# A change to a kernel

A Trainium2 kernel in raw Bass. Each change is traced through the code before it is run; then its result is given, and at the end why.

## The inputs

From the reference program:

~~~python
kernel_name = 'mk_gnn_preln_d1_gnn_r8_573406'
_drawn_inputs = setup_inputs
def setup_inputs(seed: int=0):
    np.random.seed(seed)
    _w = jnp.asarray
    def _rec_inputs():
        import jax
        import jax.numpy as jnp
        _gk = jax.random.key(seed)
        x = -0.000202 + 1 * jax.random.normal(jax.random.fold_in(_gk, 1), (6250, 128), jnp.float32)
        src = jax.random.randint(jax.random.fold_in(_gk, 2), (200000,), 0, 6250, jnp.int32)
        dst = jnp.minimum((6250 * jax.random.uniform(jax.random.fold_in(_gk, 3), (200000,)) ** 2.0).astype(jnp.int32), 49999)
        _o = jnp.argsort(dst, stable=True)
        src = src[_o]
        dst = dst[_o]
        edge_attr_128 = -5.16925e-05 + 1.00005 * jax.random.normal(jax.random.fold_in(_gk, 12), (200000, 128), jnp.float32)
        return (x, src, dst, edge_attr_128)
    x, src, dst, edge_attr_128 = _rec_inputs()
    def _L0_gnn_setup():
        import jax, jax.numpy as jnp
        import numpy as np
        C = 128
        N_NODES = 6250
        N_EDGES = 100000
        BN_EPS = 1e-05
        def batchnorm(h, w, b):
            mu = jnp.mean(h, axis=0)
            var = jnp.mean((h - mu) ** 2, axis=0)
            return (h - mu) * jax.lax.rsqrt(var + BN_EPS) * w + b
        key = jax.random.key(seed)
        ks = jax.random.split(key, 10)
        lim1 = 1.0 / np.sqrt(2 * C)
        lim2 = 1.0 / np.sqrt(2 * C)
        return {'x': jax.random.normal(ks[0], (N_NODES, C), dtype=jnp.float32), 'edge_index': jax.random.randint(ks[1], (2, N_EDGES), 0, N_NODES), 'edge_attr': jax.random.normal(ks[2], (N_EDGES, C), dtype=jnp.float32), 'u': jax.random.normal(ks[3], (256, C), dtype=jnp.float32), 'batch': jax.random.randint(ks[4], (N_NODES,), 0, 256), 'w1': jax.random.uniform(ks[5], (C, 2 * C), jnp.float32, -lim1, lim1), 'b1': jax.random.uniform(ks[6], (C,), jnp.float32, -lim1, lim1), 'bn1_w': jnp.ones((C,), jnp.float32), 'bn1_b': jnp.zeros((C,), jnp.float32), 'w2': jax.random.uniform(ks[7], (C, 2 * C), jnp.float32, -lim2, lim2), 'b2': jax.random.uniform(ks[8], (C,), jnp.float32, -lim2, lim2), 'bn2_w': jnp.ones((C,), jnp.float32), 'bn2_b': jnp.zeros((C,), jnp.float32)}
    _L0_gnn_all = _L0_gnn_setup()
    _L0_gnn_in = {k: v for k, v in _L0_gnn_all.items() if k in ('u', 'w1', 'b1', 'bn1_w', 'bn1_b', 'w2', 'b2', 'bn2_w', 'bn2_b')}
    del _L0_gnn_all
    return {'x': x, 'src': src, 'dst': dst, 'edge_attr_128': edge_attr_128, 'L0_gnn_u': _L0_gnn_in['u'], 'L0_gnn_w1': _L0_gnn_in['w1'], 'L0_gnn_b1': _L0_gnn_in['b1'], 'L0_gnn_bn1_w': _L0_gnn_in['bn1_w'], 'L0_gnn_bn1_b': _L0_gnn_in['bn1_b'], 'L0_gnn_w2': _L0_gnn_in['w2'], 'L0_gnn_b2': _L0_gnn_in['b2'], 'L0_gnn_bn2_w': _L0_gnn_in['bn2_w'], 'L0_gnn_bn2_b': _L0_gnn_in['bn2_b']}
def setup_inputs(seed=0):
    import zlib
    import numpy as np
    out = dict(_drawn_inputs(seed))
    spreads = {'L0_gnn_bn1_w': (1.0, 0.586),
     'L0_gnn_bn1_b': (0.0, 0.8),
     'L0_gnn_bn2_w': (1.0, 0.2),
     'L0_gnn_bn2_b': (0.0, 0.1)}
    factors = {'L0_gnn_b1': 8.0, 'L0_gnn_b2': 8.0}
    for name, (base, spread) in spreads.items():
        noise = np.random.default_rng([zlib.crc32(name.encode()), seed]).standard_normal(out[name].shape)
        drawn = base * np.exp(spread * noise) if base else spread * noise
        out[name] = jnp.asarray(drawn.astype(out[name].dtype))
    for name, factor in factors.items():
        out[name] = (out[name] * factor).astype(out[name].dtype)
    return out
~~~

## The kernel

This version passes the check below. Parts that the changes do not touch are left out, as marked.

~~~python
from contextlib import ExitStack
import concourse.bass as bass
from concourse import mybir
F32 = mybir.dt.float32
BF16 = mybir.dt.bfloat16
I32 = mybir.dt.int32
U32 = mybir.dt.uint32
ALU = mybir.AluOpType
ACT = mybir.ActivationFunctionType
AX_X = mybir.AxisListType.X
ds = bass.ds
P = 128
K = 4
GE = P * K
U = 12
H = 3
CU = U // H
EB = 6
NPS = 3
PU = U // 2
WIN = 48
HALF = 64
BANK = 512
LN_EPS = 1e-5
BN_EPS = 1e-5
LT = 7
def wait(eng, sem, value):
    if isinstance(value, int) and value <= 0:
        return
    eng.wait_ge(sem, value)
def norm(it, s, unroll):
    return it + s // unroll, s % unroll
def exists(it):
    return not (isinstance(it, int) and it < 0)
def gnn_kernel(nc, x, src, dst, edge_attr, w1, b1, bn1_w, bn1_b, w2, b2, bn2_w, bn2_b, out):
    N, C = x.shape
    E = edge_attr.shape[0]
    assert C == P
    NT = -(-N // P)
    NP = NT * P
    N_LAST = N - (NT - 1) * P
    LTURNS = NT // LT
    assert LTURNS * LT == NT
    FULL = E // GE
    TURNS = FULL // U
    SHORT = FULL - TURNS * U
    assert TURNS >= 3 and SHORT == EB and FULL % H == 0
    TAIL_ROWS = (E - FULL * GE) // K
    assert 0 < TAIL_ROWS < P and FULL * GE + TAIL_ROWS * K == E
    GROUPS = FULL + 1
    BLK = -(-GROUPS // P)
    B_ROWS = FULL - (BLK - 1) * P
    TAIL_E = TAIL_ROWS * K
    TAIL = (TURNS, SHORT)
    CHUNKS = FULL // H
    SWIN = BANK
    NWIN = -(-N // SWIN)
    TABLE = max(NWIN * SWIN, N + WIN)
    PARTS = TURNS - 1
    COLS = -(-N // PARTS)
    assert PARTS <= P and PARTS * COLS <= TABLE and 2 * COLS <= GROUPS * K
    CH = BANK
    CHF = N // CH
# ... lines 64 to 66 left out
    CH_TAIL = N - CHF * CH
    assert CH_TAIL <= P
    p_dram = nc.dram_tensor("p_table", [NP, C], F32, kind="Internal").ap()
    z_dram = nc.dram_tensor("z_edges", [CHUNKS + 1, P, H * GE], F32, kind="Internal").ap()
    cnt_dram = nc.dram_tensor("counts", [PARTS * COLS], F32, kind="Internal").ap()
    inv_dram = nc.dram_tensor("inverse_counts", [PARTS * COLS], F32, kind="Internal").ap()
    base_dram = nc.dram_tensor("base_row_dram", [BLK * P], I32, kind="Internal").ap()
    with ExitStack() as ctx:
        def sb(name, shape, dt=F32):
            return ctx.enter_context(nc.sbuf_tensor(name, shape, dt))
        def sem(name):
            return ctx.enter_context(nc.semaphore(name))
        ps = ctx.enter_context(nc.psum_tensor("ps", [P, 8, BANK], F32))
# ... lines 80 to 84 left out
        iota = sb("iota", [P, SWIN])
# ... lines 86 to 99 left out
        IB = BLK * GE
# ... lines 101 to 120 left out
        hot_bf = sb("hot_bf", [P, NPS, K, WIN], BF16)
        one_hot = sb("one_hot", [P, NPS, 2, K, HALF])
        win_rows = sb("win_rows", [P, 2, C])
        stats = sb("stats", [P, GROUPS, 6])
        src_space = src_idx[:, :, :].rearrange("p g k -> p (g k)").bitcast(F32)
# ... lines 126 to 178 left out
        e_turned = sem("e_turned")
        eT_ready = sem("eT_ready")
        z_ready = sem("z_ready")
        z_counted = sem("z_counted")
        z_saved = sem("z_saved")
        bn_step = sem("bn_step")
        bn_root = sem("bn_root")
        bn1_ready = sem("bn1_ready")
        cnt_hot = sem("cnt_hot")
        cnt_ready = sem("cnt_ready")
        cnt_added = sem("cnt_added")
        counts_cleared = sem("counts_cleared")
        z_in = [sem(f"z_in{c}") for c in range(CU)]
        lin_ready = sem("lin_ready")
        lin_turned = sem("lin_turned")
        exp_ready = sem("exp_ready")
        elu_ready = sem("elu_ready")
        hot_cleared = sem("hot_cleared")
        hot_ready = sem("hot_ready")
        win_ready = sem("win_ready")
        rows_copied = sem("rows_copied")
        win_turned = sem("win_turned")
        win_added = sem("win_added")
        slow_in = sem("slow_in")
        slow_exp = sem("slow_exp")
        slow_lin = sem("slow_lin")
        slow_elu = sem("slow_elu")
        slow_turned = sem("slow_turned")
        slow_edges = sem("slow_edges")
        slow_dst = sem("slow_dst")
        slow_hot = sem("slow_hot")
        slow_win = sem("slow_win")
        slow_added = sem("slow_added")
        cnt_out = sem("cnt_out")
        cnt_in = sem("cnt_in")
        cnt_step = sem("cnt_step")
        inv_out = sem("inv_out")
# ... lines 216 to 218 left out
        y_ready = sem("y_ready")
        y_kept = sem("y_kept")
        y_counted = sem("y_counted")
        bn2_ready = sem("bn2_ready")
        yexp_ready = sem("yexp_ready")
        ylin_ready = sem("ylin_ready")
        yelu_ready = sem("yelu_ready")
        yelu_turned = sem("yelu_turned")
        res_ready = sem("res_ready")
        res_out = [sem(f"res_out{s}") for s in range(U3)]
        e_full = edge_attr[0:FULL * GE, :].rearrange("(g p k) c -> p g (k c)", p=P, k=K)
        e_tail = edge_attr[FULL * GE:E, :].rearrange("(p k) c -> p (k c)", k=K)
        out_full = out[0:CHF * CH, :].rearrange("(n t p) c -> p n t c", p=P, t=CH // P)
        def count(it, s):
            return it * U + s
        edge_bank = [ps[:, b, :] for b in range(NPS)]
        z_bank = [ps[:, NPS + b, :] for b in range(NPS)]
        win_bank = [ps[:, 6 + b, :] for b in range(2)]
        y_bank = [ps[:, b, :] for b in range(U3)]
        turn_bank = [ps[:, U3 + b, :] for b in range(U3)]
        def uses(it, s, depth):
            return it * (U // depth) + s // depth
        def edge_turns(eng, turn):
            turn(0, U)
            with eng.Fori(1, TURNS) as it:
                turn(it, U)
            turn(TURNS, SHORT)
        def node_turns(eng, turn, first=0, last=LTURNS):
            turn(first)
            with eng.Fori(first + 1, last) as it:
                turn(it)
        def load_indices(eng, raw_idx, ids, landed):
            b0 = (BLK - 1) * P * GE
            eng.dma_start(raw_idx[:, 0:BLK - 1, :], ids[0:b0].rearrange("(j g e) -> g j e", g=P, e=GE)).then_inc(landed, 16)
            eng.dma_start(raw_idx[0:B_ROWS, BLK - 1, :], ids[b0:FULL * GE].rearrange("(g e) -> g e", e=GE)).then_inc(landed, 16)
            eng.dma_start(raw_idx[B_ROWS:B_ROWS + 1, BLK - 1, 0:TAIL_E],
                          ids[FULL * GE:E].rearrange("(g e) -> g e", g=1)).then_inc(landed, 16)
            eng.dma_start(raw_idx[B_ROWS:B_ROWS + 1, BLK - 1, TAIL_E:GE],
                          ids[FULL * GE:FULL * GE + GE - TAIL_E].rearrange("(g e) -> g e", g=1)).then_inc(landed, 16)
        def node_chunks(eng, step):
            for s in range(U3):
                step(0, s, CH)
            with eng.Fori(1, TURNS3) as it:
                for s in range(U3):
                    step(it, s, CH)
            step(TURNS3, 0, CH_TAIL)
        block = ctx.enter_context(nc.Block())
        @block.sync
        def _(sp):
            def load_x(t0, t1, landed):
                sp.dma_start(x_sb[:, t0:t1, :], x[t0 * P:t1 * P, :].rearrange("(t p) c -> p t c", p=P)).then_inc(landed, 16)
# ... lines 270 to 282 left out
            def turn_a(it):
                sp.wait_ge(p_added, it + 1)
                sp.dma_start(p_view[:, ds(it, 1), :, :].rearrange("p n t c -> p (n t) c"),
                             p_st.rearrange("p (t c) -> p t c", c=C)).then_inc(p_out, 16)
# ... lines 287 to 289 left out
            def load_edges(it, c):
                n = count(it, c * H)
                half = c % 2
                wait(sp, e_turned, n - EB + H)
                sp.dma_start(e_buf[:, half * H:(half + 1) * H, :], e_full[:, ds(n, H), :]).then_inc(e_in[half], 16)
            def store_z(it, c):
                half = c % 2
                wait(sp, z_saved, count(it, c * H + H))
                sp.dma_start(z_dram[ds(it * CU + c, 1), :, :].rearrange("n p f -> (n p) f"),
                             z_buf[:, half * H:(half + 1) * H, :].rearrange("p a b -> p (a b)")).then_inc(z_out[half], 16)
            def turn_b(it, groups, base_step=False):
                for c in range(groups // H):
                    load_edges(it, c)
                    if base_step and c == 1:
                        sp.wait_ge(base_ready, 1)
                        sp.dma_start(base_dram.rearrange("(j g) -> g j", g=P), base_i[:, :], allow_slow_non_contiguous=True).then_inc(base_out, 16)
                        sp.wait_ge(base_out, 16)
                        sp.dma_start(base_row[:, :], base_dram.rearrange("(o g) -> o g", o=1)).then_inc(base_in, 16)
                    before, slot = norm(it, c - 2, CU)
                    if exists(before):
                        store_z(before, slot)
            turn_b(0, U, base_step=True)
            with sp.Fori(1, TURNS) as it:
# ... lines 313 to 315 left out
            sp.wait_ge(e_turned, FULL - H)
            sp.dma_start(e_buf[0:TAIL_ROWS, 0, :], e_tail).then_inc(e_in[0], 16)
            for c in range(n_tail - 2, n_tail):
                store_z(TURNS, c)
# ... lines 320 to 324 left out
            def all_z_stored():
                sp.wait_ge(z_out[0], 16 * (CHUNKS // 2 + 1))
                sp.wait_ge(z_out[1], 16 * (CHUNKS // 2))
            def load_z(it, c):
                if isinstance(it, int) and it == 0 and c == 2:
                    all_z_stored()
                    sp.wait_ge(z_counted, GROUPS)
                wait(sp, lin_ready, (it - 1) * PU + -(-(c * H + H) // 2))
                sp.dma_start(zi_buf[:, c * H:(c + 1) * H, :].rearrange("p a b -> p (a b)"),
                             z_dram[ds(it * CU + c, 1), :, :].rearrange("n p f -> (n p) f")).then_inc(z_in[c], 16)
            def invert_counts():
                sp.dma_start(cnt_dram.rearrange("(o n) -> o n", o=1), agg[0:1, 1, 0:PARTS * COLS]).then_inc(cnt_out, 16)
                sp.wait_ge(cnt_out, 16)
                sp.dma_start(cnt_part, cnt_dram.rearrange("(p n) -> p n", p=PARTS)).then_inc(cnt_in, 16)
                sp.wait_ge(cnt_step, 3)
                sp.dma_start(inv_dram.rearrange("(p n) -> p n", p=PARTS), inv_part).then_inc(inv_out, 16)
            def take_inverse(n):
                sp.dma_start(agg[:, 1, ds(n * COLS, COLS)], inv_dram[ds(n * COLS, COLS)].partition_broadcast(P)).then_inc(inv_in, 16)
            def turn_c(it, groups):
                for c in range(groups // H):
                    load_z(it, c)
                    if not isinstance(it, int) and c == 0:
                        sp.wait_ge(inv_out, 16)
                        take_inverse(it - 1)
                if isinstance(it, int) and it == 0:
                    sp.wait_ge(cnt_added, GROUPS + 1)
                    invert_counts()
            sp.wait_ge(flag_ready, 1)
            wide = sp.value_load(flag[0:1, 0:1], min_val=0, max_val=N)
            with sp.If(wide < WIN):
                edge_turns(sp, turn_c)
                sp.wait_ge(lin_ready, (TURNS - 1) * PU + -(-(SHORT + 1) // 2))
                sp.dma_start(zi_buf[:, SHORT, 0:TAIL_E], z_dram[CHUNKS, :, 0:TAIL_E]).then_inc(z_in[SHORT // H], 16)
            with sp.Else():
                all_z_stored()
# ... lines 360 to 371 left out
            def store_res(it, s):
                wait(sp, res_ready, it * U3 + s + 1)
                sp.dma_start(out_full[:, ds(it * U3 + s, 1), :, :].rearrange("p n t c -> p (n t) c"),
                             res_buf[:, s, :].rearrange("p (t c) -> p t c", c=C)).then_inc(res_out[s], 16)
# ... lines 376 to 384 left out
        def _(pool):
# ... lines 386 to 408 left out
            def take_indices(it, c, n):
                for s in range(c * H, c * H + H):
                    wait(pool, g_in[s], 16 * K * it)
                pool.tensor_copy(idx_now[:, c * H:c * H + n, :], src_idx[:, ds(count(it, c * H), n), :]).then_inc(idx_copied, 1)
            def gather(s, rows):
                for k in range(K):
                    pool.indirect_dma_start(
                        out=g_buf[0:rows, s, k * C:(k + 1) * C], out_offset=None,
                        in_=p_dram[:, :],
                        in_offset=bass.IndirectOffsetOnAxis(ap=idx_now[0:rows, s, k:k + 1].bitcast(U32), axis=0),
                    ).then_inc(g_in[s], 16)
            def turn_b(it, groups):
                for c in range(groups // H):
                    pool.wait_ge(idx_copied, it * CU + c + 1)
                    wait(pool, z_ready, count(it - 1, c * H + H))
                    if isinstance(it, int) and it == 0 and c == 1:
                        pool.wait_ge(idx_kept, BLK)
                    if isinstance(it, int) and it == TURNS and c == groups // H - 1:
                        take_indices(TURNS, c + 1, 1)
                    else:
                        take_indices(*norm(it, c + 1, CU), H)
                    for s in range(c * H, c * H + H):
                        gather(s, P)
# ... lines 432 to 435 left out
            pool.wait_ge(idx_copied, CHUNKS + 1)
            pool.wait_ge(z_ready, count(TURNS - 1, SHORT + 1))
            gather(SHORT, TAIL_ROWS)
            pool.wait_ge(bn_step, 1)
# ... lines 440 to 442 left out
            def line(it, q, groups, cols):
                m = it * PU + q
                for c in sorted({2 * q // H, (2 * q + groups - 1) // H}):
                    pool.wait_ge(z_in[c], 16 * (it + 1))
                wait(pool, lin_turned, m - NPS + 1)
            def line_now(it, q, groups, cols):
                f = q % NPS * 2
                pool.tensor_scalar(f_buf[:, f:f + 2, :].rearrange("p a b -> p (a b)")[:, 0:cols],
                                   zi_buf[:, 2 * q:2 * q + 2, :].rearrange("p a b -> p (a b)")[:, 0:cols],
                                   bn_k[:, 1:2], bn_k[:, 4:5], ALU.mult, ALU.add).then_inc(lin_ready, 1)
            def turn_c(it, groups):
                for q in range(groups // 2):
                    after, slot = norm(it, q + 2, PU)
                    following = (after, slot, 2, 2 * GE)
                    if isinstance(it, int) and it == TURNS and slot == SHORT // 2:
                        following = (TURNS, slot, 1, TAIL_E)
                    ends = isinstance(it, int) and it == TURNS and slot > SHORT // 2
                    if not ends:
                        line(*following)
                        line_now(*following)
# ... lines 463 to 477 left out
            def ratio(it, s, cols):
                n = it * U3 + s
                cs = ds(n * CH, cols)
                wait(pool, mean_ready, n - U3 + 1)
                pool.tensor_tensor(ratio_buf[:, s, 0:cols], agg[:, 0, cs], agg[:, 1, cs], ALU.mult).then_inc(ratio_ready, 1)
# ... lines 483 to 488 left out
        def _(pe):
            pe.wait_ge(consts_ready, 6)
            pe.wait_ge(w_in, 32)
            for i, w in enumerate((w1_sb, w2_sb)):
                for j in range(2):
                    last = pe.transpose(ps[:, 6, (2 * i + j) * C:(2 * i + j + 1) * C], w[:, j * C:(j + 1) * C], ident[:, :])
            last.then_inc(w_turned, 1)
            def turn_indices(what, ready, value, first):
                pe.wait_ge(ready, value)
                for n in range(first, first + BLK):
                    if n >= 2:
                        pe.wait_ge(idx_kept, n - 1)
                    for k in range(K):
                        last = pe.transpose(ps[:, 7 - n % 2, k * P:(k + 1) * P], what[:, n - first, k:GE:K], ident[:, :])
                    last.then_inc(idx_turned, 1)
            tr_bank = ps[:, 0:2, :].rearrange("p a b -> p (a b)")
            p_bank = ps[:, 2:4, :].rearrange("p a b -> p (a b)")
            pe.wait_ge(wT_ready, 2)
            def turn_a(it):
                wait(pe, hT_copied, it)
                for t in range(LT):
                    pe.wait_ge(h_ready, it * LT + t + 1)
                    last = pe.transpose(tr_bank[:, t * P:(t + 1) * P], h_st[:, t * P:(t + 1) * P], ident[:, :])
                last.then_inc(h_turned, 1)
                pe.wait_ge(hT_copied, it + 1)
                wait(pe, p_added, it)
                for t in range(LT):
                    last = pe.matmul(p_bank[:, t * P:(t + 1) * P], hT_st[:, t * P:(t + 1) * P], wT[:, 0, :], start=True, stop=True)
                last.then_inc(p_product, 1)
            node_turns(pe, turn_a)
            turn_indices(src_f, idx_float, 1, 0)
# ... lines 520 to 522 left out
            pe.wait_ge(idx_kept, 3 * BLK)
            pe.transpose(ps[0:1, 6, 0:P], dspan1[:, 0:1], ident[:, :]).then_inc(span_turned, 1)
            pe.wait_ge(p_added, LTURNS)
            pe.wait_ge(flag_ready, 1)
            def turn_edges(it, s, rows):
                n = count(it, s)
                if s % H == 0:
                    pe.wait_ge(e_in[s // H % 2], 16 * (uses(it, s, EB) + 1))
                wait(pe, eT_ready, n - NPS + 1)
                for k in range(K):
                    last = pe.transpose(edge_bank[s % NPS][:, k * rows:(k + 1) * rows],
                                        e_buf[0:rows, s % EB, k * C:(k + 1) * C], ident[0:rows, 0:rows])
                last.then_inc(e_turned, 1)
            def product(it, s, rows):
                n = count(it, s)
                bank = z_bank[s % NPS]
                pe.wait_ge(eT_ready, n + 1)
                wait(pe, z_saved, n - NPS + 1)
                pe.matmul(bank[:, 0:K * rows], wT[:, 1, :], t_buf[:, s % NPS, 0:K * rows], start=True, stop=False)
                pe.wait_ge(g_in[s], 16 * K * (it + 1))
                for k in range(K):
                    last = pe.matmul(bank[:, k * rows:(k + 1) * rows], g_buf[0:rows, s, k * C:(k + 1) * C],
                                     ident[0:rows, 0:rows], start=False, stop=(k == K - 1))
                last.then_inc(z_ready, 1)
            def window_counts(it, s, rows):
                n = count(it, s)
                pe.wait_ge(cnt_hot, n + 1)
                wait(pe, cnt_added, n)
                for k in range(K):
                    last = pe.matmul(win_bank[s % 2][:, 0:WIN], ones_bf[0:rows, :], hot_bf[0:rows, s % NPS, k, :],
                                     start=(k == 0), stop=(k == K - 1))
                last.then_inc(cnt_ready, 1)
            def turn_b(it, groups):
                for s in range(groups):
                    if isinstance(it, int) and it == TURNS and s == groups - 1:
                        turn_edges(*TAIL, TAIL_ROWS)
                    else:
                        turn_edges(*norm(it, s + 1, U), P)
                    window_counts(it, s, P)
                    product(it, s, P)
            turn_edges(0, 0, P)
            edge_turns(pe, turn_b)
            window_counts(*TAIL, TAIL_ROWS)
            product(*TAIL, TAIL_ROWS)
            pe.wait_ge(z_saved, GROUPS)
            pe.wait_ge(cnt_added, GROUPS + 1)
            pair_bank = [ps[:, 2 * b:2 * b + 2, :] for b in range(2)]
            def turn_lines(it, q, groups, rows):
                m = it * PU + q
                f = q % NPS * 2
                pe.wait_ge(lin_ready, m + 1)
                wait(pe, elu_ready, m - 2 + 1)
                for g in range(groups):
                    for k in range(K):
                        last = pe.transpose(pair_bank[q % 2][0:rows, g, k * C:(k + 1) * C],
                                            f_buf[:, f + g, k * rows:(k + 1) * rows], ident[:, :])
                last.then_inc(lin_turned, 1)
            def windows(it, q, groups, rows):
                m = it * PU + q
                pe.wait_ge(elu_ready, m + 1)
                pe.wait_ge(hot_ready, m + 1)
                wait(pe, rows_copied, m - 2 + 1)
                for k in range(K):
                    for g in range(groups):
                        last = pe.matmul(ps[g * HALF:(g + 1) * HALF, 4 + q % 2, 0:C], one_hot[0:rows, q % NPS, g, k, :],
                                         m_buf[0:rows, q % NPS * 2 + g, k * C:(k + 1) * C],
                                         start=(k == 0), stop=(k == K - 1), tile_position=(0, g * HALF))
                last.then_inc(win_ready, 1)
            def turn_windows(it, q, groups):
                m = it * PU + q
                used = groups * HALF
                pe.wait_ge(rows_copied, m + 1)
                wait(pe, win_added, 2 * (m - 1))
                pe.transpose(ps[:, 6 + q % 2, 0:used], win_rows[0:used, q % 2, :], ident[0:used, 0:used]).then_inc(win_turned, 1)
            def turn_c(it, groups):
                for q in range(groups // 2):
                    turn_lines(it, q, 2, P)
                    before, slot = norm(it, q - 1, PU)
                    if exists(before):
                        windows(before, slot, 2, P)
                    before, slot = norm(it, q - 2, PU)
                    if exists(before):
                        turn_windows(before, slot, 2)
            pe.wait_ge(flag_ready, 1)
            wide = pe.value_load(flag[0:1, 0:1], min_val=0, max_val=N)
            with pe.If(wide < WIN):
                edge_turns(pe, turn_c)
                turn_lines(TURNS, SHORT // 2, 1, TAIL_ROWS)
                windows(TURNS, SHORT // 2 - 1, 2, P)
                turn_windows(TURNS, SHORT // 2 - 2, 2)
                windows(TURNS, SHORT // 2, 1, TAIL_ROWS)
                turn_windows(TURNS, SHORT // 2 - 1, 2)
                turn_windows(TURNS, SHORT // 2, 1)
            with pe.Else():
                def slow_group(n, rows):
                    pe.wait_ge(slow_elu, n + 2)
                    for k in range(K):
                        last = pe.transpose(edge_bank[0][0:rows, k * C:(k + 1) * C],
                                            z_buf[:, 0, k * rows:(k + 1) * rows], ident[:, :])
                    last.then_inc(slow_turned, 1)
                    with pe.Fori(0, NWIN) as w:
                        pe.wait_ge(slow_edges, n + 1)
                        step = n * NWIN + w
                        pe.wait_ge(slow_hot, step + 1)
                        pe.wait_ge(slow_added, step + 1)
                        hot = z_buf[0:rows, 2:2 + K, :]
                        for k in range(K):
                            pe.matmul(win_bank[0][:, :], g_buf[0:rows, 0, k * C:(k + 1) * C], hot[:, k, :],
                                      start=(k == 0), stop=(k == K - 1))
                        for k in range(K):
                            last = pe.matmul(win_bank[1][:, :], ones_bf[0:rows, :], hot[:, k, :].bitcast(BF16)[:, 1:2 * SWIN:2],
                                             start=(k == 0), stop=(k == K - 1))
                        last.then_inc(slow_win, 1)
                with pe.Fori(0, FULL) as n:
                    slow_group(n, P)
                slow_group(FULL, TAIL_ROWS)
            def node_product(it, s, cols):
                n = it * U3 + s
                pe.wait_ge(mean_ready, n + 1)
                wait(pe, y_kept, n - U3 + 1)
                cs = ds(n * CH, cols)
                pe.matmul(y_bank[s][:, 0:cols], wT[:, 2, :], hT[:, cs], start=True, stop=False)
                pe.matmul(y_bank[s][:, 0:cols], wT[:, 3, :], t_buf[:, s, 0:cols], start=False, stop=True).then_inc(y_ready, 1)
            def turn_nodes(it, s, cols):
                n = it * U3 + s
                pe.wait_ge(yelu_ready, n + 1)
                wait(pe, res_ready, n - U3 + 1)
                for t in range(-(-cols // P)):
                    rows = min(P, cols - t * P)
                    last = pe.transpose(turn_bank[s][0:rows, t * C:(t + 1) * C], node_buf[:, s, t * P:t * P + rows], ident[:, :])
                last.then_inc(yelu_turned, 1)
            node_chunks(pe, node_product)
            node_chunks(pe, turn_nodes)
        @block.scalar
        def _(act):
# ... lines 658 to 660 left out
            def keep_indices(kept, first):
                for n in range(first, first + BLK):
                    j = n - first
                    act.wait_ge(idx_turned, n + 1)
                    size = min(P, GROUPS - j * P)
                    act.activation(kept[:, j * P:j * P + size, :].rearrange("p g k -> p k g"),
                                   ps[:, 7 - n % 2, :].rearrange("p (k g) -> p k g", k=K)[:, :, 0:size], ACT.Copy).then_inc(idx_kept, 1)
            tr_bank = ps[:, 0:2, :].rearrange("p a b -> p (a b)")
            def rectify(it):
                act.wait_ge(ln_ready, it + 1)
                wait(act, h_turned, it)
                for t in range(LT):
                    act.activation(h_st[:, t * P:(t + 1) * P], x_sb[:, ds(it * LT + t, 1), :].rearrange("p n c -> p (n c)"),
                                   ACT.Relu, bias=ln_bias[:, ds(it * LT + t, 1)], scale=rstd[:, ds(it * LT + t, 1)]).then_inc(h_ready, 1)
            def copy_hT(it):
                act.wait_ge(h_turned, it + 1)
                wait(act, p_product, it)
                wait(act, hT_saved, it)
                act.activation(hT_st, tr_bank[:, 0:LT * P], ACT.Copy).then_inc(hT_copied, 1)
            def turn_a(it):
                rectify(it)
                copy_hT(it)
# ... lines 683 to 686 left out
            def keep_eT(it, s, rows):
                n = count(it, s)
                act.wait_ge(e_turned, n + 1)
                wait(act, z_ready, n - NPS + 1)
                act.activation(t_buf[:, s % NPS, 0:K * rows], edge_bank[s % NPS][:, 0:K * rows], ACT.Copy).then_inc(eT_ready, 1)
            def keep_z(it, s, rows):
                n = count(it, s)
                act.wait_ge(z_ready, n + 1)
                if s % H == 0:
                    wait(act, z_out[s // H % 2], 16 * uses(it, s, EB))
                wait(act, z_counted, n - EB + 1)
                act.activation(z_buf[:, s % EB, 0:K * rows], z_bank[s % NPS][:, 0:K * rows], ACT.Copy).then_inc(z_saved, 1)
            def turn_b(it, groups):
                for s in range(groups):
                    keep_eT(it, s, P)
                    before, slot = norm(it, s - 1, U)
                    if exists(before):
                        keep_z(before, slot, P)
            edge_turns(act, turn_b)
            keep_eT(*TAIL, TAIL_ROWS)
            keep_z(TURNS, SHORT - 1, P)
            keep_z(*TAIL, TAIL_ROWS)
            def exponent(it, q, groups, rows):
                m = it * PU + q
                act.wait_ge(lin_turned, m + 1)
                wait(act, win_ready, m - NPS + 1)
                f = q % NPS * 2
                b = q % 2 * 2
                act.activation(m_buf[0:rows, f:f + groups, :], ps[0:rows, b:b + groups, :], ACT.Exp,
                               bias=minus_one[0:rows, 0:1]).then_inc(exp_ready, 1)
            def copy_rows(it, q, groups):
                m = it * PU + q
                used = groups * HALF
                act.wait_ge(win_ready, m + 1)
                wait(act, win_turned, m - 2 + 1)
                act.activation(win_rows[0:used, q % 2, :], ps[0:used, 4 + q % 2, 0:C], ACT.Copy).then_inc(rows_copied, 1)
            def turn_c(it, groups):
                for q in range(groups // 2):
                    before, slot = norm(it, q - 2, PU)
                    if exists(before):
                        copy_rows(before, slot, 2)
                    exponent(it, q, 2, P)
            act.wait_ge(flag_ready, 1)
            wide = act.value_load(flag[0:1, 0:1], min_val=0, max_val=N)
            act.wait_ge(bn1_ready, 1)
            with act.If(wide < WIN):
                edge_turns(act, turn_c)
                copy_rows(TURNS, SHORT // 2 - 2, 2)
                exponent(TURNS, SHORT // 2, 1, TAIL_ROWS)
                copy_rows(TURNS, SHORT // 2 - 1, 2)
                copy_rows(TURNS, SHORT // 2, 1)
            with act.Else():
                def slow_group(n, rows):
                    act.wait_ge(slow_in, 16 * (n + 1))
                    act.activation(t_buf[:, 0, 0:K * rows], e_buf[:, 0, 0:K * rows], ACT.Exp,
                                   bias=bn_k[:, 3:4], scale=bn_k[:, 1:2]).then_inc(slow_exp, 1)
                    act.wait_ge(slow_turned, n + 2)
                    act.wait_ge(slow_win, n * NWIN + 1)
                    act.activation(g_buf[0:rows, 0, :], edge_bank[0][0:rows, :], ACT.Copy).then_inc(slow_edges, 1)
                with act.Fori(0, FULL) as n:
                    slow_group(n, P)
                slow_group(FULL, TAIL_ROWS)
            def keep_y(it, s, cols):
                n = it * U3 + s
                act.wait_ge(y_ready, n + 1)
                act.activation(hT[:, ds(n * CH, cols)], y_bank[s][:, 0:cols], ACT.Identity, bias=vecs[:, 2:3]).then_inc(y_kept, 1)
            def node_exponent(it, s, cols):
                n = it * U3 + s
                wait(act, yelu_turned, n - U3 + 1)
                act.activation(t_buf[:, s, 0:cols], hT[:, ds(n * CH, cols)], ACT.Exp,
                               bias=bn2_k[:, 3:4], scale=bn2_k[:, 1:2]).then_inc(yexp_ready, 1)
                act.activation(node_buf[:, s, 0:cols], hT[:, ds(n * CH, cols)], ACT.Identity,
                               bias=bn2_k[:, 4:5], scale=bn2_k[:, 1:2]).then_inc(ylin_ready, 1)
# ... lines 760 to 763 left out
        def _(dve):
            p_bank = ps[:, 2:4, :].rearrange("p a b -> p (a b)")
            def layer_statistics(it):
                for t in range(it * LT, it * LT + LT):
                    dve.bn_stats(ln_st[:, t, :], x_sb[:, t, :])
                dve.drain()
                for t in range(it * LT, it * LT + LT):
                    dve.bn_aggr(ln_mv[:, t, :], ln_st[:, t, :]).then_inc(ln_step, 1)
            def node_table(it):
                dve.wait_ge(hT_copied, it + 1)
                dve.tensor_copy(hT[:, ds(it * LT * P, LT * P)], hT_st).then_inc(hT_saved, 1)
                dve.wait_ge(p_product, it + 1)
                wait(dve, p_out, 16 * it)
                dve.tensor_tensor(p_st.rearrange("p (t c) -> p t c", c=C), p_bank[:, 0:LT * P].rearrange("p (t c) -> p t c", c=C),
                                  b1_rows[:, :].unsqueeze(1).to_broadcast([P, LT, C]), ALU.add).then_inc(p_added, 1)
            dve.wait_ge(x_first, 16)
            layer_statistics(0)
            dve.wait_ge(w_turned, 1)
            dve.tensor_copy(wT[:, 0:3, :].rearrange("p a b -> p (a b)"), ps[:, 6, 0:3 * C]).then_inc(wT_ready, 1)
            dve.tensor_scalar(wT[:, 3, :], ps[:, 6, 3 * C:4 * C], -1.0, None, ALU.mult).then_inc(wT_ready, 1)
            AHEAD = 3
            dve.wait_ge(x_second, 16)
# ... lines 786 to 798 left out
            dve.tensor_copy(dst_f, dst_raw).then_inc(idx_float, 1)
            dve.wait_ge(idx_float, 2)
            dve.tensor_reduce(dmin[:, :], dst_f, AX_X, ALU.min).then_inc(dminmax, 1)
            dve.tensor_reduce(dmax[:, :], dst_f, AX_X, ALU.max).then_inc(dminmax, 1)
            dve.wait_ge(dminmax, 2)
            for j in range(BLK):
                dve.tensor_scalar(rel_f[:, j, :], dst_f[:, j, :], dmin[:, j:j + 1], None, ALU.subtract).then_inc(rel_ready, 1)
            dve.tensor_copy(base_i[:, :], dmin[:, :]).then_inc(base_ready, 1)
            dve.tensor_tensor(dspan[:, :], dmax[:, :], dmin[:, :], ALU.subtract).then_inc(span_step, 1)
            dve.wait_ge(span_step, 1)
            dve.tensor_reduce(dspan1[:, :], dspan[:, :], AX_X, ALU.max).then_inc(span_step, 1)
            dve.wait_ge(span_turned, 1)
            dve.tensor_reduce(span_all[:, :], ps[0:1, 6, 0:P], AX_X, ALU.max).then_inc(span_step, 1)
            dve.wait_ge(span_step, 3)
            dve.tensor_copy(flag[:, :], span_all[:, :]).then_inc(flag_ready, 1)
            dve.wait_ge(idx_kept, 3 * BLK)
            dve.memset(agg_flat, 0.0).then_inc(cnt_added, 1)
            dve.memset(one_hot[:, :, :, :, :].rearrange("p n g k w -> p (n g k w)"), 0.0).then_inc(hot_cleared, 1)
            dve.wait_ge(hot_cleared, 1)
            dve.wait_ge(base_in, 16)
            def statistics(it, s, rows):
                n = count(it, s)
                dve.wait_ge(z_saved, n + 1)
                dve.bn_stats(stats[:, ds(n, 1), :].rearrange("p n f -> p (n f)"), z_buf[:, s % EB, 0:K * rows]).then_inc(z_counted, 1)
            def hot(matrix, n, groups, rows):
                return dve.tensor_tensor(
                    matrix,
                    rel_dst[0:rows, ds(n, groups), :].rearrange("p n k -> p (n k)").unsqueeze(2).to_broadcast([rows, groups * K, WIN]),
                    iota[0:rows, 0:WIN].unsqueeze(1).to_broadcast([rows, groups * K, WIN]),
                    ALU.is_equal)
            def count_hot(it, s, rows):
                n = count(it, s)
                wait(dve, cnt_ready, n - NPS + 1)
                hot(hot_bf[0:rows, s % NPS, :, :], n, 1, rows).then_inc(cnt_hot, 1)
            def add_counts(it, s):
                n = count(it, s)
                base = dve.value_load(base_row[0:1, ds(n, 1)], min_val=0, max_val=N - 1)
                dve.wait_ge(cnt_ready, n + 1)
                dve.wait_ge(cnt_added, n + 1)
                table = agg[:, 1, ds(base, WIN)]
                dve.tensor_tensor(table, table, win_bank[s % 2][:, 0:WIN], ALU.add).then_inc(cnt_added, 1)
            def turn_b(it, groups):
                for s in range(groups):
                    count_hot(it, s, P)
                    before, slot = norm(it, s - 1, U)
                    if exists(before):
                        add_counts(before, slot)
                        statistics(before, slot, P)
            edge_turns(dve, turn_b)
            count_hot(*TAIL, TAIL_ROWS)
            add_counts(TURNS, SHORT - 1)
            statistics(TURNS, SHORT - 1, P)
            add_counts(*TAIL)
            statistics(*TAIL, TAIL_ROWS)
            def bn_constants(mv, k, weight, bias, first, root):
                dve.wait_ge(bn_root, root)
                dve.tensor_tensor(k[:, 1:2], k[:, 0:1], weight, ALU.mult).then_inc(bn_step, 1)
                dve.wait_ge(bn_step, first + 1)
                dve.tensor_tensor(k[:, 2:3], mv[:, 0:1], k[:, 1:2], ALU.mult).then_inc(bn_step, 1)
                dve.wait_ge(bn_step, first + 2)
                dve.tensor_tensor(k[:, 3:4], bias, k[:, 2:3], ALU.subtract).then_inc(bn_step, 1)
                dve.wait_ge(bn_step, first + 3)
                dve.tensor_scalar(k[:, 4:5], k[:, 3:4], 1.0, None, ALU.add).then_inc(bn_step, 1)
                dve.wait_ge(bn_step, first + 4)
            dve.wait_ge(z_counted, GROUPS)
            dve.bn_aggr(bn_mv[:, :], stats[:, :, :].rearrange("p n f -> p (n f)")).then_inc(bn_step, 1)
            bn_constants(bn_mv, bn_k, vecs[:, 0:1], vecs[:, 1:2], 1, 2)
            dve.engine_nop().then_inc(bn1_ready, 1)
            def elu(it, q, groups, rows):
                m = it * PU + q
                f = q % NPS * 2
                b = q % 2 * 2
                edges = m_buf[0:rows, f:f + groups, :]
                dve.wait_ge(exp_ready, m + 1)
                dve.scalar_tensor_tensor(out=edges, in0=edges, scalar=1.0, in1=ps[0:rows, b:b + groups, :],
                                         op0=ALU.min, op1=ALU.max).then_inc(elu_ready, 1)
            def sum_hot(it, q, groups, rows):
                m = it * PU + q
                wait(dve, win_ready, m - NPS + 1)
                hot(one_hot[0:rows, q % NPS, 0:groups, :, 0:WIN].rearrange("p g k w -> p (g k) w"),
                    count(it, 2 * q), groups, rows).then_inc(hot_ready, 1)
            def add_window(it, q, g):
                n = count(it, 2 * q + g)
                base = dve.value_load(base_row[0:1, ds(n, 1)], min_val=0, max_val=N - 1)
                dve.wait_ge(win_turned, it * PU + q + 1)
                wait(dve, win_added, n)
                table = agg[:, 0, ds(base, WIN)]
                dve.tensor_tensor(table, table, ps[:, 6 + q % 2, g * HALF:g * HALF + WIN], ALU.add).then_inc(win_added, 1)
            def invert_counts():
                dve.wait_ge(cnt_in, 16)
                dve.tensor_scalar(inv_part, cnt_part, 1.0, None, ALU.max).then_inc(cnt_step, 1)
                dve.wait_ge(cnt_step, 1)
                dve.reciprocal(inv_part, inv_part).then_inc(cnt_step, 1)
                dve.wait_ge(cnt_step, 2)
                dve.scalar_tensor_tensor(out=inv_part, in0=cnt_part, scalar=1.0, in1=inv_part, op0=ALU.min, op1=ALU.mult).then_inc(cnt_step, 1)
            LAG_C = 3
            def turn_c(it, groups):
                for q in range(groups // 2):
                    elu(it, q, 2, P)
                    if isinstance(it, int) and it == 0 and q == 2:
                        invert_counts()
                    before, slot = norm(it, q - LAG_C, PU)
                    if exists(before):
                        add_window(before, slot, 0)
                    if isinstance(it, int) and it == TURNS and q == SHORT // 2 - 1:
                        sum_hot(TURNS, SHORT // 2, 1, TAIL_ROWS)
                    else:
                        sum_hot(*norm(it, q + 1, PU), 2, P)
                    if exists(before):
                        add_window(before, slot, 1)
            wide = dve.value_load(flag[0:1, 0:1], min_val=0, max_val=N)
            with dve.If(wide < WIN):
                sum_hot(0, 0, 2, P)
                edge_turns(dve, turn_c)
                elu(TURNS, SHORT // 2, 1, TAIL_ROWS)
                for q in range(SHORT // 2 - LAG_C, SHORT // 2):
                    for g in range(2):
                        add_window(*norm(TURNS, q, PU), g)
                add_window(TURNS, SHORT // 2, 0)
            with dve.Else():
                for ahead in (slow_elu, slow_turned, slow_win):
                    dve.engine_nop().then_inc(ahead, 1)
                dve.wait_ge(cnt_added, GROUPS + 1)
                dve.memset(agg[:, 1, :], 0.0).then_inc(slow_added, 1)
                dve.wait_ge(slow_added, 1)
                def slow_group(n, rows):
                    line = z_buf[:, 0, 0:K * rows]
                    now = one_hot[:, 0, 0, 0, 0:K]
                    dve.wait_ge(slow_in, 16 * (n + 1))
                    dve.wait_ge(slow_turned, n + 1)
                    dve.tensor_scalar(line, e_buf[:, 0, 0:K * rows], bn_k[:, 1:2], bn_k[:, 4:5], ALU.mult, ALU.add).then_inc(slow_lin, 1)
# ... lines 930 to 934 left out
                    with dve.Fori(0, NWIN) as w:
# ... lines 936 to 938 left out
                        for k in range(K):
                            last = dve.tensor_scalar(z_buf[:, 2 + k, :], iota[:, :], now[:, k:k + 1], None, ALU.is_equal)
                        last.then_inc(slow_hot, 1)
                        dve.wait_ge(slow_hot, step + 1)
                        dve.tensor_scalar(now, now, float(SWIN), None, ALU.subtract).then_inc(slow_dst, 1)
                        dve.wait_ge(slow_win, step + 2)
                        table = agg[:, :, ds(w * SWIN, SWIN)]
                        dve.tensor_tensor(table, table, ps[:, 6:8, :], ALU.add).then_inc(slow_added, 1)
                        dve.wait_ge(slow_added, step + 2)
                with dve.Fori(0, FULL) as n:
                    slow_group(n, P)
                slow_group(FULL, TAIL_ROWS)
                invert_counts()
            def mean(it, s, cols):
                n = it * U3 + s
                dve.wait_ge(ratio_ready, n + 1)
                wait(dve, y_ready, n - U3 + 1)
                dve.scalar_tensor_tensor(out=t_buf[:, s, 0:cols], in0=agg[:, 1, ds(n * CH, cols)], scalar=0.0,
                                         in1=ratio_buf[:, s, 0:cols], op0=ALU.is_gt, op1=ALU.subtract).then_inc(mean_ready, 1)
            def node_statistics(it, s, cols):
                n = it * U3 + s
                dve.wait_ge(y_kept, n + 1)
                dve.bn_stats(stats2[:, ds(n, 1), :].rearrange("p n f -> p (n f)"), hT[:, ds(n * CH, cols)]).then_inc(y_counted, 1)
            def node_elu(it, s, cols):
                n = it * U3 + s
                line = node_buf[:, s, 0:cols]
                dve.wait_ge(ylin_ready, n + 1)
                dve.wait_ge(yexp_ready, n + 1)
                dve.scalar_tensor_tensor(out=line, in0=t_buf[:, s, 0:cols], scalar=1.0, in1=line,
                                         op0=ALU.min, op1=ALU.max).then_inc(yelu_ready, 1)
            def residual(it, s, cols):
                n = it * U3 + s
                tiles = -(-cols // P)
                rows = min(P, cols)
                dve.wait_ge(yelu_turned, n + 1)
                wait(dve, res_out[s], 16 * it)
                dve.scalar_tensor_tensor(out=res_buf[0:rows, s, 0:tiles * C], in0=turn_bank[s][0:rows, 0:tiles * C], scalar=-1.0,
                                         in1=x_sb[0:rows, ds(n * (CH // P), tiles), :].rearrange("p t c -> p (t c)"),
                                         op0=ALU.add, op1=ALU.add).then_inc(res_ready, 1)
            LAG = 2
            for first, second in ((mean, node_statistics), (node_elu, residual)):
                def turn_nodes(it, chunks, cols):
                    for s in range(chunks):
                        first(it, s, cols)
                        before, slot = norm(it, s - LAG, U3)
                        if exists(before):
                            second(before, slot, CH)
                turn_nodes(0, U3, CH)
# ... lines 987 to 996 left out
_INS = ["x", "src", "dst", "edge_attr_128", "L0_gnn_w1", "L0_gnn_b1", "L0_gnn_bn1_w", "L0_gnn_bn1_b",
        "L0_gnn_w2", "L0_gnn_b2", "L0_gnn_bn2_w", "L0_gnn_bn2_b"]
def kernel(**inputs):
# ... lines 1000 to 1005 left out
    for name in _INS:
        a = _np.ascontiguousarray(inputs[name])
        arrays[f"in_{name}"] = a
        args.append(nc.dram_tensor(f"in_{name}", a.shape, _mybir.dt.from_np(a.dtype), kind="ExternalInput").ap())
    shape = inputs["x"].shape
    args.append(nc.dram_tensor("out_0", shape, _mybir.dt.float32, kind="ExternalOutput").ap())
# ... lines 1012 to 1015 left out
~~~

## The check

Each version is built for the chip and then run in the instruction-level simulator with its race detector on. The run must end, and the outputs must be finite and agree with the reference within bounds. A version can fail by a data race, a semaphore race, a deadlock, NaN or inf, wrong values, a read of memory that it has not written, or a refusal by the build. The simulator fills memory that was never written with NaN and refuses most reads of bytes that still belong to an earlier tile. The race detector takes semaphore waits and drains, with what follows from them, as order. Queue order serves between TensorE's matmuls and transposes, except in the row-tile case below; on another engine it does not order a compute instruction's write after an earlier compute instruction's read, whatever the distance. It also counts as data races, when nothing orders them, two engines on one PSUM bank and 32-partition quadrant, reads included; two matmuls from different row tiles of one tiling mode into one bank and quadrant; and two Pool instructions in which different Q7 cores both read or both write the same 16 partitions, the cores being counted from each operand's start partition. A wait on an engine's compute instruction covers its earlier compute instructions. Most reads of SBUF or PSUM bytes last written under another tensor's name are refused, padding included.

## Change 1, to the kernel above

~~~diff
--- before.py
+++ after.py
@@ -194,6 +194,7 @@
         exp_ready = sem("exp_ready")
         elu_ready = sem("elu_ready")
         hot_cleared = sem("hot_cleared")
+        iota_kept = sem("iota_kept")
         hot_ready = sem("hot_ready")
         win_ready = sem("win_ready")
         rows_copied = sem("rows_copied")
@@ -234,6 +235,7 @@
         edge_bank = [ps[:, b, :] for b in range(NPS)]
         z_bank = [ps[:, NPS + b, :] for b in range(NPS)]
         win_bank = [ps[:, 6 + b, :] for b in range(2)]
+        iota_row = ps[:, 7, 256:256 + WIN]
         y_bank = [ps[:, b, :] for b in range(U3)]
         turn_bank = [ps[:, U3 + b, :] for b in range(U3)]
         def uses(it, s, depth):
@@ -597,10 +599,10 @@
             def turn_c(it, groups):
                 for q in range(groups // 2):
                     turn_lines(it, q, 2, P)
-                    before, slot = norm(it, q - 1, PU)
+                    before, slot = norm(it, q - 2, PU)
                     if exists(before):
                         windows(before, slot, 2, P)
-                    before, slot = norm(it, q - 2, PU)
+                    before, slot = norm(it, q - 3, PU)
                     if exists(before):
                         turn_windows(before, slot, 2)
             pe.wait_ge(flag_ready, 1)
@@ -608,6 +610,8 @@
             with pe.If(wide < WIN):
                 edge_turns(pe, turn_c)
                 turn_lines(TURNS, SHORT // 2, 1, TAIL_ROWS)
+                windows(TURNS, SHORT // 2 - 2, 2, P)
+                turn_windows(TURNS, SHORT // 2 - 3, 2)
                 windows(TURNS, SHORT // 2 - 1, 2, P)
                 turn_windows(TURNS, SHORT // 2 - 2, 2)
                 windows(TURNS, SHORT // 2, 1, TAIL_ROWS)
@@ -722,17 +726,17 @@
                 act.activation(win_rows[0:used, q % 2, :], ps[0:used, 4 + q % 2, 0:C], ACT.Copy).then_inc(rows_copied, 1)
             def turn_c(it, groups):
                 for q in range(groups // 2):
+                    exponent(it, q, 2, P)
                     before, slot = norm(it, q - 2, PU)
                     if exists(before):
                         copy_rows(before, slot, 2)
-                    exponent(it, q, 2, P)
             act.wait_ge(flag_ready, 1)
             wide = act.value_load(flag[0:1, 0:1], min_val=0, max_val=N)
             act.wait_ge(bn1_ready, 1)
             with act.If(wide < WIN):
                 edge_turns(act, turn_c)
+                exponent(TURNS, SHORT // 2, 1, TAIL_ROWS)
                 copy_rows(TURNS, SHORT // 2 - 2, 2)
-                exponent(TURNS, SHORT // 2, 1, TAIL_ROWS)
                 copy_rows(TURNS, SHORT // 2 - 1, 2)
                 copy_rows(TURNS, SHORT // 2, 1)
             with act.Else():
@@ -814,7 +818,9 @@
             dve.wait_ge(idx_kept, 3 * BLK)
             dve.memset(agg_flat, 0.0).then_inc(cnt_added, 1)
             dve.memset(one_hot[:, :, :, :, :].rearrange("p n g k w -> p (n g k w)"), 0.0).then_inc(hot_cleared, 1)
+            dve.tensor_copy(iota_row, iota[:, 0:WIN]).then_inc(iota_kept, 1)
             dve.wait_ge(hot_cleared, 1)
+            dve.wait_ge(iota_kept, 1)
             dve.wait_ge(base_in, 16)
             def statistics(it, s, rows):
                 n = count(it, s)
@@ -824,7 +830,7 @@
                 return dve.tensor_tensor(
                     matrix,
                     rel_dst[0:rows, ds(n, groups), :].rearrange("p n k -> p (n k)").unsqueeze(2).to_broadcast([rows, groups * K, WIN]),
-                    iota[0:rows, 0:WIN].unsqueeze(1).to_broadcast([rows, groups * K, WIN]),
+                    iota_row[0:rows, :].unsqueeze(1).to_broadcast([rows, groups * K, WIN]),
                     ALU.is_equal)
             def count_hot(it, s, rows):
                 n = count(it, s)
~~~

### Trace

1. The diff in order.
 - New semaphore `iota_kept`.
 - `iota_row = ps[:, 7, 256:256 + WIN]`: bank 7, fp32 columns 256 to 303, all four quadrants.
 - TensorE `turn_c`: `windows` lags by 2 instead of 1, `turn_windows` by 3 instead of 2 (banks 4/5 and 6/7).
 - TensorE tail: two calls added.
 - ScalarE `turn_c` and tail: `exponent` moves ahead of `copy_rows`.
 - VectorE: a `tensor_copy` of `iota` into `iota_row`, with a wait.
 - `hot()` reads `iota_row` instead of `iota`.

2. Is the new copy legal and ordered? It writes fp32 to PSUM, a 4-byte dtype. The earlier users of bank 7 are the index transposes and ScalarE's `keep_indices`, and `dve.wait_ge(idx_kept, 3 * BLK)` stands before the copy. TensorE's next write of bank 7 is `window_counts(0, 1)`, behind `cnt_hot` 2, which follows `iota_kept`. The source `iota` is SBUF. Its writer is left out; TensorE waited `consts_ready` 6 before `w_turned`, which VectorE has taken. The copy holds.

3. Is the `hot` operand legal? Its inputs are `rel_dst` in SBUF and `iota_row` in PSUM, so only one tensor input comes from PSUM. The Trainium skill's PSUM page allows that. Shapes stay [rows, groups*4, 48].

4. Do matmuls destroy the stored row? `window_counts` writes `win_bank[s % 2][:, 0:WIN]`, columns 0 to 47, and phase C's transposes write columns 0 to 127. Clearing written-bits leaves data alone, so columns 256 to 303 keep 0..47. In the slow branch the full bank is overwritten, but the printed lines there compare with `iota`, not `hot`. Values survive.

5. Does the bank have two users at once in phase B? Constants: FULL = 390, TURNS = 32, SHORT = 6, U = 12, so `s % 2` equals n % 2, and odd n writes bank 7.
 VectorE order: count_hot(0), count_hot(1), add_counts(0), statistics(0), count_hot(2), add_counts(1), and so on.
 TensorE `window_counts(0, 1)` waits `cnt_hot` >= 2 and `cnt_added` >= 1. The second is met by the memset. Its four matmuls then write bank 7, partitions 0 to 127, and raise `cnt_ready` to 2.
 VectorE count_hot(2) has `wait(dve, cnt_ready, 2 - 3 + 1)`, value 0, which emits nothing. Before it, add_counts(0) waits `cnt_ready` >= 1, meaning matmul group 0 only, and statistics(0) waits `z_saved` >= 1. Group 1 comes on TensorE after `product(0, 0)`, so `z_saved` 1 says nothing about group 1's end. In the other direction, group 1 needs only count_hot(1). So count_hot(2) reads bank 7 with nothing ordering it against group 1's write to the same bank and quadrants.

6. Does a middle trip differ? For n = 13, TensorE waits `cnt_hot` 14 and `cnt_added` 13 (through add_counts(11)). VectorE's count_hot(14) waits `cnt_ready` 12 and follows add_counts(12), which waited `cnt_ready` 13, meaning group 12. Group 13, in bank 7, remains open beside it. At the end, group 389 against count_hot(390) is the same: the reader waits 388 itself and 389 through add_counts(388). The gap recurs for every odd n. The Trainium skill's PSUM page says a different address in the same bank and quadrant still collides, so the disjoint columns do not help.

7. Does phase C share it? `turn_windows` of odd q transposes into bank 7, while `sum_hot` waits only `win_ready`. For q = 1, the transpose comes in TensorE trip 4 after windows(2). Sum_hot(5) in VectorE trip 4 follows add_window(1, 0), which waits `win_turned` 2, so that one is ordered. The reverse side: turn_windows(1) waits `rows_copied` 2, `win_added` 0 and, through windows(2), `hot_ready` 3. Sum_hot(4), in VectorE trip 3, itself waits `win_ready` 2 only and follows add_window(0, 0), which waits `win_turned` 1, and nothing makes the transpose wait for it except turn_lines(4), which waits `elu_ready` 3, issued before sum_hot(4). This is a second open pair.

8. Can the new lags deadlock? At trip q, exponent(q) needs `lin_turned` q+1 and windows(q-3), which ran in TensorE trip q-1. copy_rows(q-2) needs windows(q-2), in TensorE trip q, whose needs are elu(q-2), sum_hot(q-2) and copy_rows(q-4), all earlier. turn_windows(q-3) needs copy_rows(q-3), in ScalarE trip q-1. VectorE add_window(q-3) needs turn_windows(q-3) in trip q. No cycle forms.
 Tail: trips 0..2 end with windows(0) and turn_windows of the previous turn's 5. The tail then runs windows 1, 2, 3 and turn_windows 0, 1, 2, 3, each once. `m_buf` slot q % 3 is released by windows(q-3), as exponent waits. The schedule change holds.

9. Weighing: build legality, values and progress hold on the printed lines. The earliest fault is count_hot(2) on VectorE reading bank 7 beside the unordered matmuls of `window_counts(0, 1)`, repeated for every odd group, with phase C behind it. The forecast is a PSUM bank race reported in phase B.

Verdict before the run: it fails with a data race (chance of passing: 3 in 100).

### Result

The version failed with a data race.

~~~text
PsumBankConflict: PSUM bank conflict (core 0): DVE READ(ps) and the earlier PE WRITE(ps) both use PSUM bank 7, partitions 0-31, and nothing orders them: the earlier instruction is PE instruction #176 and engine DVE is only synchronized with PE instructions through #168.
Prior Instruction I-1915 :  PE Matmult out=[dt.float32@ps_set+3584:[[4096, 128], [1, 48]]] in=[dt.bfloat16@hot_bf_set+336:[[576, 128], [1, 48]], dt.bfloat16@ones_bf_set:[[128, 128], [1, 128]]] start_tensor_calc=False stop_tensor_calc=True tile_size=(128, 128) tile_position=(0, 0)  update:S[cnt_ready]++1
Current Instruction I-4129 : DVE TensorTensor out=[dt.bfloat16@hot_bf_set+384:[[576, 128], [1, 192]]] in=[dt.float32@rel_dst_set+8:[[1564, 128], [1, 4], [0, 48]], dt.float32@ps_set+3840:[[4096, 128], [0, 4], [1, 48]]] op=AluOpType.is_equal  update:S[cnt_hot]++1
~~~

## Trying a fix

Step 5 found it: `rel_dst_set+8` and `hot_bf_set+384` are count_hot(2), reading bank 7 at `ps_set+3840`; PE #176, `hot_bf_set+336` into `ps_set+3584`, is group 1's k = 3 matmul, past the synchronized #168. Step 7's transposes in phase C need ordering too.

~~~diff
--- before.py
+++ after.py
@@ -596,4 +596,6 @@
                 pe.wait_ge(rows_copied, m + 1)
                 wait(pe, win_added, 2 * (m - 1))
+                hots = min(m + 4, TURNS * PU + SHORT // 2 + 1) if isinstance(it, int) else m + 4
+                pe.wait_ge(hot_ready, hots)
                 pe.transpose(ps[:, 6 + q % 2, 0:used], win_rows[0:used, q % 2, :], ident[0:used, 0:used]).then_inc(win_turned, 1)
             def turn_c(it, groups):
@@ -835,5 +837,5 @@
             def count_hot(it, s, rows):
                 n = count(it, s)
-                wait(dve, cnt_ready, n - NPS + 1)
+                wait(dve, cnt_ready, n)
                 hot(hot_bf[0:rows, s % NPS, :, :], n, 1, rows).then_inc(cnt_hot, 1)
             def add_counts(it, s):
~~~

count_hot(n) now follows group n - 1, while group n already follows it. In phase C, turn_windows(m) follows sum_hot(m + 3), and sum_hot(m + 4) follows add_window(m, 0). sum_hot(m + 3) needs only windows(m), issued earlier. The tail is capped at the 196 hots issued, so no wait exceeds its supply. The main new risk is deadlock; the recount finds no cycle. Left-out users of bank 7 remain a smaller risk. Chance of passing: 88 in 100.

The patched version passed the check.

The pass confirms both waits together, not either alone; the patched version was not run on a chip. The row stays in bank 7 and the lags stay. "needs only windows(m)" is false: `sum_hot(m + 3)` also stands behind `add_window(m - 1, 0)` and `elu(m + 2)`, whose needs TensorE issues earlier. Waits for odd n in `count_hot` and even m in `turn_windows` order more than bank 7 needs, giving up overlap.

## Why change 1 failed

Before the change `hot()` read `iota` in SBUF, so it touched no PSUM bank and the wait in `count_hot` had only the `hot_bf` slot to protect.

The rule, from the check's text and the Trainium skill's PSUM page, goes by bank and quadrant, not address. That page measures TensorE writes against VectorE reads in one bank and quadrant as `PSUM_COLLISION` with wrong data, so a chip is harmed when the two overlap in time (not run).

The trace in hindsight. Step 5 decided it: it named the exact pair in the message. Step 6 recounts well: group 389 raises `cnt_ready` to 390, while the reader has waited for 388 and, through `add_counts(388)`, 389. The second pair in step 7, `sum_hot(4)` against `turn_windows(1)`, stands in the code, but no run shows it: the failing run stopped in phase B, and the patched version already orders it. The pass of the patched version, which keeps the new lags, agrees with step 8 that they do not deadlock. Step 2 leaned on the left-out writer of `iota`, and step 4 on partly left-out slow lines.

To carry over. When a constant operand is moved into spare columns of a PSUM bank, check the write that fills it and each of its reads against every other engine's access to that bank and quadrant, and count the waits for each pair, since disjoint columns give no protection.
